# A change to a kernel

A Trainium2 kernel in raw Bass. Each change is traced through the code before it is run; then its result is given, and at the end why.

## The inputs

From the reference program:

~~~python
kernel_name = 'mk_adaln_ffn_d1_seqx_r4_1817b6'
~~~

The reference program's inputs, by name, type and shape:

~~~text
x: float32 [8, 256, 1024]
itok_B_0_7: int32 [8]
L0_cond_W: float32 [1024, 1024]
L0_cond_Wr: float32 [8, 1024]
L0_cond_A: float32 [8, 16, 1024]
L0_cond_B: float32 [8, 1024, 16]
L0_ffn_weight: float32 [1024, 1024]
L0_ffn_bias: float32 [1024]
L0_ffn_centroids: float32 [64, 1024]
L0_ffn_assignments: int32 [1024]
~~~

## The kernel

This version passes the check below. Parts that the changes do not touch are left out, as marked.

~~~python
from contextlib import ExitStack
import concourse.bass as bass
from concourse import mybir
ALU = mybir.AluOpType
ACT = mybir.ActivationFunctionType
AX_X = mybir.AxisListType.X
F32 = mybir.dt.float32
F32R = mybir.dt.float32r
BF16 = mybir.dt.bfloat16
I32 = mybir.dt.int32
U32 = mybir.dt.uint32
P = 128
HALF = 512
QUARTER = HALF // 2
LANG_BIAS = 5.0
SCALING = 2.0
THRESHOLD = 0.01
TEMPERATURE = 0.1
NB, S, D, O, FO = 8, 256, 1024, 1024, 1024
E, R, C = 8, 16, 64
ER = E * R
NT = NB * S // P
NPAIR = NT // 2
KD = D // P
KO = O // P
KG = KD + 1
KH = KD // 2
AW = ER + E
AWG = AW + C
LO_A = AWG + C
LO_END = LO_A + AW
A1 = (HALF - C) // 2
A2 = (HALF - A1) // 2
PIECES = 4
JP = KO // PIECES
NQ = 4
STEPS = [(0, 1), (1, 2), (2, 3), (3, 4), (4, 6), (6, 8)]
R11, R21, R22, T1, T2, T3, T4 = range(7)
S1, S2, S3, S4 = range(4)
ROUTER_STEPS = 13
SOFT_STEPS = 8
WARM_UP = 19
BANK_G = [3, 2]
BANK_AW = [0, 4]
BANK_HGT = 6
BANK_X, BANK_Y, BANK_V, BANK_W = range(4)
def adaln_ffn_kernel(nc, x, xt, ids, w9, wq, awt, v1, v2, bias, assign, out):
    x_t = x.rearrange("b s d -> (b s) d")
    out_t = out.rearrange("b s d -> (b s) d")
    with ExitStack() as ctx:
        def sb(name, shape, dt, stack=ctx):
            return stack.enter_context(nc.sbuf_tensor(name, shape, dt))
        def sb_split(name, shape, stack=ctx):
            with nc.sbuf_tensor(name + "_raw", shape, F32) as raw:
                pass
            return raw, sb(name + "_lo", shape, F32R, stack)
        def sem(name):
            return ctx.enter_context(nc.semaphore(name))
# ... lines 59 to 98 left out
        gb3_raw, gb3_lo = sb_split("gb3", [P, 3, HALF])
# ... lines 100 to 135 left out
        sl_a_hi = sb("sl_a_hi", [P, KD, P], F32R)
# ... lines 137 to 142 left out
        ps = ctx.enter_context(nc.psum_tensor("ps", [P, 8, HALF], F32))
        def ps_aw(n):
            at = BANK_AW[n % 2]
            return ps[:, at:at + 2, :]
# ... lines 147 to 162 left out
        w_landed = [sem(f"w_landed{b}") for b in range(2)]
        w_hi_done = sem("w_hi_done")
        w_split = sem("w_split")
# ... lines 166 to 171 left out
        setup_step = sem("setup_step")
        g_ready = sem("g_ready")
        g_evicted = sem("g_evicted")
        cent_split = sem("cent_split")
        t_step = sem("t_step")
        t_made = sem("t_made")
        r_hi = sem("r_hi")
        t_hi = sem("t_hi")
        gop_split = sem("gop_split")
        gbd_made = sem("gbd_made")
# ... lines 182 to 207 left out
        sa_hi = sem("sa_hi")
# ... lines 209 to 227 left out
        sum21 = sem("sum21")
        sum22 = sem("sum22")
        based = [sem(f"based{c}") for c in range(2)]
        masked = [sem(f"masked{c}") for c in range(2)]
        result = [sem(f"result{c}") for c in range(2)]
        block = ctx.enter_context(nc.Block())
        W9 = list(range(KG)) + list(range(1, KG)) + [0]
        def w_count(q):
            return q - NQ + 1
        def bank_of(m):
            return NQ + m if m < NQ else BANK_G[(m + 1) % 2]
        def blocks_before(q):
            return q + 1 if q < KG else KG + 2 * (q - KG) + 2
        def chunk_number(n, c):
            return KG + 2 * n + c + 1
        @block.sync
        def _(sp):
            def flat(tile):
                return tile.rearrange("p k t -> p (k t)")
            def load_w(q):
                b = q % 2
                if q <= KG:
                    if q >= NQ + 2:
                        sp.wait_ge(w_split, w_count(q - 2))
                    sp.dma_start(flat(wraw[b][:]), w9[W9[q]]).then_inc(w_landed[b], 16)
                else:
                    sp.wait_ge(g_ready, blocks_before(q - 2))
                    sp.dma_start(flat(w_in_place[b][:]), w9[W9[q]]).then_inc(w_landed[b], 16)
            def load_xt(c, tile):
                sp.dma_start(flat(xt_raw[c][:]), xt[tile]).then_inc(xt_landed[c], 16)
            def load_first(p):
                j0, j1 = STEPS[p]
                at = slice(j0 * HALF, j1 * HALF)
                sp.dma_start(flat(vt1_raw[:, j0:j1, :]), v1[:, at]).then_inc(v1_landed[p], 16)
                sp.dma_start(flat(wq_raw[:, j0:j1, :]), wq[:, at]).then_inc(wq_landed[p], 16)
            def load_v2(p):
                sp.dma_start(flat(vt2_raw[:, JP * p:JP * p + JP, :]), v2[p]).then_inc(v2_landed[p], 16)
            def load_nat(i, c):
                s = i % 2
                if i >= 2:
                    sp.wait_ge(out_stored[s][c], 16 * (i // 2))
                sp.dma_start(nat[s][c][:], x_t[(2 * i + c) * P:(2 * i + c + 1) * P, :]).then_inc(nat_landed[s][c], 16)
            def store(i, c):
                s = i % 2
                sp.wait_ge(result[c], i + 1)
                sp.dma_start(out_t[(2 * i + c) * P:(2 * i + c + 1) * P, :], nat[s][c][:]).then_inc(out_stored[s][c], 16)
            for p in range(len(STEPS)):
                load_first(p)
            load_w(4)
            load_w(5)
            sp.dma_start(flat(awt_raw[:]), awt).then_inc(awt_landed, 16)
            sp.dma_start(ids_raw[:], ids.partition_broadcast(P)).then_inc(ids_landed, 16)
            sp.dma_start(as_raw[:], assign.partition_broadcast(C)).then_inc(assign_landed, 16)
            load_w(6)
            load_w(7)
            sp.wait_ge(g_ready, NQ)
            for p in range(PIECES):
                load_v2(p)
            load_w(8)
            load_w(9)
            load_xt(0, 0)
            load_xt(1, 1)
            load_w(10)
            for n in range(1, NPAIR):
                sp.wait_ge(aw_ready[0], n)
                load_xt(0, 2 * n)
                load_w(n + KG + 1)
                sp.wait_ge(aw_ready[1], n)
                load_xt(1, 2 * n + 1)
            sp.wait_ge(aw_ready[0], NPAIR)
            load_xt(0, 0)
            sp.wait_ge(aw_ready[1], NPAIR)
            load_xt(1, 1)
            sp.dma_start(bias_row[:], bias.partition_broadcast(P)).then_inc(bias_landed, 16)
            sp.wait_ge(g_ready, blocks_before(2 * KG - 1))
            for i in range(2):
                for c in range(2):
                    load_nat(i, c)
            for i in range(NPAIR):
                if i + 1 < NPAIR:
                    sp.wait_ge(s_made, i + 1)
                    sp.wait_ge(sa_split, i + 1)
                    load_xt(0, 2 * i + 2)
                    sp.wait_ge(s22_split, i + 1)
                    load_xt(1, 2 * i + 3)
                if i >= 1:
# ... lines 314 to 319 left out
            store(i, 1)
            parts = [slice(HALF, FO), slice(0, QUARTER), slice(QUARTER, HALF)]
            for n, cols in enumerate(parts):
                sp.wait_ge(result[0], i + 2 + n)
                sp.dma_start(out_t[2 * i * P:(2 * i + 1) * P, cols],
                             nat[i % 2][0][:, cols]).then_inc(out_stored[i % 2][0], 16)
            for s in range(2):
                for c in range(2):
                    sp.wait_ge(out_stored[s][c], 16 * (NPAIR // 2 + (2 if s == i % 2 and c == 0 else 0)))
        @block.gpsimd
        def _(pool):
            nc.gpsimd.memset(ident[:], 0.0).then_inc(const_ready, 1)
            pool.wait_ge(const_ready, 1)
            nc.gpsimd.affine_select(out=ident[:], in_=ident[:], compare_op=ALU.not_equal, fill=1.0, base=0,
                                    pattern=[[-1, P]], channel_multiplier=1).then_inc(const_ready, 1)
            nc.gpsimd.iota(iota8[:], [[1, E]], base=0, channel_multiplier=0,
                           allow_small_or_imprecise_dtypes=True).then_inc(const_ready, 1)
            nc.gpsimd.iota(pidx[:], [[0, 1]], base=0, channel_multiplier=1,
                           allow_small_or_imprecise_dtypes=True).then_inc(const_ready, 1)
            nc.gpsimd.memset(ones_b[:], 1.0).then_inc(const_ready, 1)
        def raw_of(kb, cols):
            at = slice(R11, T3 + 1, T3) if kb % 2 == 0 else slice(R21, R22 + 1)
            return gop_raw[:, at, kb // 2, cols]
        def chunk_cols(c):
            return slice(A1 + c * A2, A1 + (c + 1) * A2)
        @block.scalar
        def _(act):
            def copy(dst, src):
                return nc.scalar.activation(dst, src, ACT.Copy)
            def split_w(q):
                b = q % 2
                if q >= NQ + 2:
                    act.wait_ge(g_ready, blocks_before(q - 2))
                act.wait_ge(w_landed[b], 16 * ((q - NQ) // 2 + 1))
                copy(w_hi[b][:], (wraw if q <= KG else w_in_place)[b][:]).then_inc(w_hi_done, 1)
            def split_first(p):
                j = slice(*STEPS[p])
                act.wait_ge(v1_landed[p], 16)
                copy(vt1_hi[:, j, :], vt1_raw[:, j, :]).then_inc(v1_hi, 1)
                act.wait_ge(wq_landed[p], 16)
                copy(wq_hi[:, j, :], wq_raw[:, j, :]).then_inc(wq_hi_done, 1)
            def split_v2(p):
                act.wait_ge(v2_landed[p], 16)
                j = slice(JP * p, JP * p + JP)
                copy(vt2_hi[:, j, :], vt2_raw[:, j, :]).then_inc(v2_hi, 1)
            def r_part(jj, cols, number):
                act.wait_ge(g_evicted, number)
                copy(gop_hi_r[:, :, jj, cols], gop_raw[:, 0:3, jj, cols]).then_inc(r_hi, 1)
            def t_part(jj):
                act.wait_ge(t_made, KH + jj + 1)
                copy(gop_hi_t[:, :, jj, :], gop_raw[:, T1:T4 + 1, jj, :]).then_inc(t_hi, 1)
            for p in range(len(STEPS)):
                split_first(p)
            split_w(4)
            split_w(5)
            def split_x(c, n):
                act.wait_ge(xt_landed[c], 16 * (n + 1))
                if n == 0:
                    act.wait_ge(w_split, w_count(KD + c))
                else:
                    act.wait_ge(aw_ready[c], n)
                copy(xt_hi[c][:], xt_raw[c][:]).then_inc(xt_hi_done[c], 1)
            for m in range(KG):
                if m == KD:
                    split_x(0, 0)
                    split_x(1, 0)
                elif m >= NQ:
                    split_w(m + 2)
                act.wait_ge(g_ready, m + 1)
                src = ps[:, bank_of(m), :]
                halves = src[:, 0:2 * A1].rearrange("p (h f) -> p h f", h=2)
                copy(gb3_raw[:, 0:2, 0:A1] if m == 0 else raw_of(m - 1, slice(0, A1)), halves)
                copy(gb[:, 0:C] if m == 0 else aw[:, m - 1, AW:AWG], src[:, 2 * A1:HALF]).then_inc(g_evicted, 1)
                if NQ <= m < NQ + PIECES:
                    split_v2(m - NQ)
                if m == 3:
                    act.wait_ge(awt_landed, 16)
                    copy(aw[:, :, 0:AW], awt_raw[:]).then_inc(awt_hi, 1)
                if m == KD:
                    split_w(m + 2)
                if m >= 2 and m % 2 == 0:
                    r_part(m // 2 - 1, slice(0, A1), m + 1)
            def evict(n, c):
                act.wait_ge(g_ready, chunk_number(n, c))
                halves = ps[:, BANK_G[c], 0:2 * A2].rearrange("p (h f) -> p h f", h=2)
                copy(raw_of(n, chunk_cols(c)) if n < KD else gb3_raw[:, 0:2, chunk_cols(c)],
                     halves).then_inc(g_evicted, 1)
            def take_rest(n):
                for c in range(2):
                    act.wait_ge(aw_ready[c], n + 1)
                if n >= 1:
                    act.wait_ge(router, ROUTER_STEPS * (n - 1) + 6)
                copy(aw_rest[:], ps_aw(n)[:, :, LO_A:LO_END]).then_inc(rest_taken, 1)
            def router_exp(n):
                act.wait_ge(router, ROUTER_STEPS * n + 5)
                nc.scalar.activation(e2[:], diff[:], ACT.Exp).then_inc(e2_ready, 1)
            def keep_hgt(n):
                act.wait_ge(hgt_ready, n + 1)
                if n == 0:
                    act.wait_ge(setup_step, 7)
                copy(hgt_all[:, 2 * n * P:(2 * n + 2) * P], ps_hgt).then_inc(hgt_stored, 1)
                if n >= 1:
                    act.wait_ge(logits_ready, n)
                copy(hgt_hi[:], ps_hgt).then_inc(hgt_hi_done, 1)
            def softmax_exp(n):
                act.wait_ge(logits_ready, n + 1)
                if n >= 1:
                    act.wait_ge(soft, SOFT_STEPS * n)
                copy(hits[:], ps_aw(n)[:, :, AWG:LO_A]).then_inc(logits_rest, 1)
                act.wait_ge(soft, SOFT_STEPS * n + 3)
                for c in range(2):
                    nc.scalar.activation(ex[:, c, :], hits[:, c, :], ACT.Exp, bias=negb[:, c:c + 1],
                                         scale=1.0 / TEMPERATURE, accum_out=esum[:, c:c + 1]).then_inc(exp_done, 1)
            for n in range(NPAIR):
                if n >= 1:
                    split_x(0, n)
                    take_rest(n - 1)
                    if n >= 2 and n % 2 == 0:
                        r_part(n // 2 - 1, slice(A1, HALF), chunk_number(n - 1, 1))
                    elif n >= 2:
                        t_part(n // 2 - 1)
                    router_exp(n - 1)
                evict(n, 0)
                if n >= 1:
                    split_x(1, n)
                    keep_hgt(n - 1)
                    split_w(n + KG + 1)
                evict(n, 1)
                if n >= 1:
                    softmax_exp(n - 1)
            def keep(dst, bank, i, free, kept):
                if i >= 1:
                    act.wait_ge(free, i)
                copy(u[:, dst, :], ps[:, 4 * (i % 2) + bank, :]).then_inc(kept, 1)
            def hi_a(i):
                act.wait_ge(xt_landed[0], 16 * (NPAIR + i + 1))
                if i == 0:
                    act.wait_ge(g_ready, blocks_before(2 * KG - 2))
                else:
                    act.wait_ge(l1_used, i)
                copy(sl_a_hi[:], xt_raw[0][:]).then_inc(sa_hi, 1)
            def hi_22(i):
                act.wait_ge(xt_landed[1], 16 * (NPAIR + i + 1))
                if i == 0:
                    act.wait_ge(g_ready, blocks_before(2 * KG - 1))
                else:
                    act.wait_ge(l22_used, i)
                copy(sl_22_hi[:], xt_raw[1][:, 1::2, :]).then_inc(s22_hi, 1)
            def hi_s(i):
                act.wait_ge(s_made, i + 1)
                act.wait_ge(w_bank, 2 * i)
                copy(sl_s_hi[:], s_raw[:]).then_inc(ss_hi, 1)
            def first_hi_s():
                act.wait_ge(g_ready, blocks_before(2 * KG - 1))
                act.wait_ge(s_step, 3)
                copy(sl_s_hi[:, 0:2], s_raw[:, 0:2]).then_inc(s12_hi, 1)
                act.wait_ge(s_made, 1)
                copy(sl_s_hi[:, 2:4], s_raw[:, 2:4]).then_inc(ss_hi, 1)
            def hi_hgm(i):
                if i == 0:
                    act.wait_ge(aw_ready[1], NPAIR)
                if i >= 2:
                    act.wait_ge(w_bank, 2 * (i - 1))
                copy(hgm_hi[i % 2][:], hgt_all[:, 2 * i * P:(2 * i + 2) * P]).then_inc(hgm_hi_done, 1)
            hi_a(0)
            r_part(KH - 1, slice(A1, HALF), chunk_number(KD - 1, 1))
            take_rest(NPAIR - 1)
            t_part(KH - 1)
            router_exp(NPAIR - 1)
            evict(KD, 0)
            hi_hgm(0)
            evict(KD, 1)
            hi_22(0)
            keep_hgt(NPAIR - 1)
            for i in range(NPAIR):
                if i == 0:
                    first_hi_s()
                else:
                    hi_s(i)
                act.wait_ge(x_bank, 3 * i + 1)
                keep(0, BANK_X, i, result[0], p1_kept)
                if i == 0:
                    act.wait_ge(gbd_made, 1)
                    copy(gb3_hi[:], gb3_raw[:]).then_inc(gb3_hi_done, 1)
                    hi_a(1)
                    softmax_exp(NPAIR - 1)
                elif i + 1 < NPAIR:
                    hi_a(i + 1)
                    hi_22(i + 1)
# ... lines 509 to 518 left out
                if i == 0:
                    act.wait_ge(mask_ready, 1)
                    copy(mask_row[:].rearrange("p (c f) -> p c f", c=2), ps[:, 6:8, :]).then_inc(mask_done, 1)
        @block.vector
        def _(dve):
            def rest(dst, src, hi):
                return nc.vector.tensor_tensor(dst, src, hi.bitcast(F32), ALU.subtract)
            def minus(dst, a, b):
                return nc.vector.tensor_tensor(dst, a, b, ALU.subtract)
            def split_w(q):
                b = q % 2
                dve.wait_ge(w_hi_done, w_count(q))
                rest(w_lo[b][:], (wraw if q <= KG else w_in_place)[b][:], w_hi[b][:]).then_inc(w_split, 1)
            def split_first(p):
                j = slice(*STEPS[p])
                dve.wait_ge(v1_hi, p + 1)
                rest(vt1_lo[:, j, :], vt1_raw[:, j, :], vt1_hi[:, j, :]).then_inc(v1_split, 1)
                dve.wait_ge(wq_hi_done, p + 1)
                rest(wq_lo[:, j, :], wq_raw[:, j, :], wq_hi[:, j, :]).then_inc(wq_split, 1)
            def split_v2(p):
                dve.wait_ge(v2_hi, p + 1)
                j = slice(JP * p, JP * p + JP)
                rest(vt2_lo[:, j, :], vt2_raw[:, j, :], vt2_hi[:, j, :]).then_inc(v2_split, 1)
            def t_sums(k, jj, cols, number):
                g = gop_raw[:, :, jj, cols]
                dve.wait_ge(g_evicted, number)
                minus(g[:, T1, :], g[:, T3, :], g[:, R11, :]).then_inc(t_step, 1)
                dve.wait_ge(t_step, 3 * k + 1)
                minus(g[:, T3, :], g[:, R22, :], g[:, T3, :]).then_inc(t_step, 1)
                minus(g[:, T2, :], g[:, R22, :], g[:, T1, :]).then_inc(t_step, 1)
                dve.wait_ge(t_step, 3 * k + 3)
                minus(g[:, T4, :], g[:, T2, :], g[:, R21, :]).then_inc(t_made, 1)
            def r_rest(k, jj, cols):
                dve.wait_ge(t_made, k + 1)
                dve.wait_ge(r_hi, k + 1)
                rest(gop_lo[:, 0:3, jj, cols], gop_raw[:, 0:3, jj, cols], gop_hi_r[:, :, jj, cols]).then_inc(gop_split, 1)
            def t_rest(jj, of):
                at = slice(T1 + of.start, T1 + of.stop)
                dve.wait_ge(t_hi, jj + 1)
                rest(gop_lo[:, at, jj, :], gop_raw[:, at, jj, :], gop_hi_t[:, of, jj, :]).then_inc(gop_split, 1)
            for p in range(len(STEPS)):
                split_first(p)
            split_w(4)
            split_w(5)
            def split_x(c, n):
                dve.wait_ge(xt_hi_done[c], n + 1)
                rest(xt_lo[c][:], xt_raw[c][:], xt_hi[c][:]).then_inc(xt_split[c], 1)
            def set_up():
                dve.wait_ge(const_ready, 5)
                dve.wait_ge(ids_landed, 16)
                dve.wait_ge(assign_landed, 16)
                nc.vector.memset(hit_sum[:], 0.0).then_inc(setup_step, 1)
                nc.vector.tensor_tensor(lang_bias[:], ids_raw[:].unsqueeze(2).broadcast_to([P, NB, E]),
                                        iota8[:].unsqueeze(1).broadcast_to([P, NB, E]),
                                        ALU.is_equal).then_inc(setup_step, 1)
                nc.vector.tensor_scalar(as_neg[:], as_raw[:], 0.0, float(C), ALU.is_lt, ALU.mult).then_inc(setup_step, 1)
                dve.wait_ge(setup_step, 3)
                nc.vector.tensor_scalar(lang_bias[:], lang_bias[:], LANG_BIAS, None, ALU.mult).then_inc(setup_step, 1)
                nc.vector.tensor_tensor(as_neg[:], as_raw[:], as_neg[:], ALU.add).then_inc(setup_step, 1)
                dve.wait_ge(setup_step, 5)
                nc.vector.tensor_scalar(as_neg[:], as_neg[:], 0.0, float(C - 1), ALU.max, ALU.min).then_inc(setup_step, 1)
                dve.wait_ge(setup_step, 6)
                nc.vector.tensor_scalar(onehot_a[:], as_neg[:], pidx[0:C, :], None, ALU.is_equal).then_inc(setup_step, 1)
            for m in range(KG):
                if m == KD:
                    split_x(0, 0)
                    split_x(1, 0)
                elif m >= NQ:
                    split_w(m + 2)
                dve.wait_ge(g_evicted, m + 1)
                cent = ps[:, bank_of(m), 2 * A1:HALF]
                if m == 0:
                    rest(gb[:, C:2 * C], cent, gb[:, 0:C]).then_inc(cent_split, 1)
                else:
                    rest(aw[:, m - 1, AWG:LO_A], cent, aw[:, m - 1, AW:AWG]).then_inc(cent_split, 1)
                if NQ <= m < NQ + PIECES:
                    split_v2(m - NQ)
                if m == 3:
                    dve.wait_ge(awt_hi, 1)
                    rest(aw[:, :, LO_A:LO_END], awt_raw[:], aw[:, :, 0:AW]).then_inc(awt_split, 1)
                if m == 3:
                    set_up()
                if m == KD:
                    split_w(m + 2)
                if m >= 2 and m % 2 == 0:
                    t_sums(m // 2 - 1, m // 2 - 1, slice(0, A1), m + 1)
                    r_rest(m // 2 - 1, m // 2 - 1, slice(0, A1))
            def route(n):
                base = ROUTER_STEPS * n
                sums = ps_aw(n)
                dve.wait_ge(rest_taken, n + 1)
                nc.vector.tensor_tensor(rl[:], sums[:, :, ER:AW], aw_rest[:, :, ER:AW], ALU.add).then_inc(router, 1)
                dve.wait_ge(router, base + 1)
                nc.vector.tensor_tensor(rl[:], rl[:], lang_bias[:, n:n + 1, :].broadcast_to([P, 2, E]),
                                        ALU.add).then_inc(router, 1)
                dve.wait_ge(router, base + 2)
                for c in range(2):
                    nc.vector.max(m8[:, c, :], rl[:, c, :]).then_inc(router, 1)
                dve.wait_ge(router, base + 4)
                nc.vector.tensor_tensor(diff[:].unsqueeze(2), m8[:, :, 1:2], m8[:, :, 0:1],
                                        ALU.subtract).then_inc(router, 1)
                nc.vector.tensor_tensor(hg[:], sums[:, :, 0:ER], aw_rest[:, :, 0:ER], ALU.add).then_inc(router, 1)
                for c in range(2):
                    nc.vector.max_index(idx8[:, c, :], m8[:, c, :], rl[:, c, :]).then_inc(router, 1)
                dve.wait_ge(router, base + 8)
                nc.vector.tensor_tensor(pick[:], iota8[:].unsqueeze(1).unsqueeze(1).broadcast_to([P, 2, 2, E]),
                                        idx8[:, :, 0:2].unsqueeze(3).broadcast_to([P, 2, 2, E]),
                                        ALU.is_equal).then_inc(router, 1)
                dve.wait_ge(e2_ready, n + 1)
                nc.vector.tensor_scalar(den[:], e2[:], 1.0, 1.0 / SCALING, ALU.add, ALU.mult).then_inc(router, 1)
                dve.wait_ge(router, base + 10)
                nc.vector.reciprocal(wts[:, :, 0], den[:]).then_inc(router, 1)
                dve.wait_ge(router, base + 11)
                nc.vector.tensor_tensor(wts[:, :, 1], wts[:, :, 0], e2[:], ALU.mult).then_inc(router, 1)
                dve.wait_ge(router, base + 12)
                nc.vector.tensor_tensor(pick[:], pick[:], wts[:].unsqueeze(3).broadcast_to([P, 2, 2, E]),
                                        ALU.mult).then_inc(router, 1)
                dve.wait_ge(router, base + 13)
                nc.vector.tensor_tensor(gates[:], pick[:, :, 0, :], pick[:, :, 1, :],
                                        ALU.add).then_inc(gates_ready, 1)
                dve.wait_ge(gates_ready, n + 1)
                nc.vector.tensor_tensor(hg[:].rearrange("p c (e r) -> p c e r", r=R),
                                        hg[:].rearrange("p c (e r) -> p c e r", r=R),
                                        gates[:].unsqueeze(3).broadcast_to([P, 2, E, R]),
                                        ALU.mult).then_inc(hg_ready, 1)
            def split_hgt(n):
                dve.wait_ge(hgt_hi_done, n + 1)
                rest(hgt_lo[:], hgt_all[:, 2 * n * P:(2 * n + 2) * P], hgt_hi[:]).then_inc(hgt_split, 1)
            def softmax_max(n):
                base = SOFT_STEPS * n
                dve.wait_ge(logits_rest, n + 1)
                nc.vector.tensor_tensor(hits[:], ps_aw(n)[:, :, AW:AWG], hits[:], ALU.add).then_inc(soft, 1)
                dve.wait_ge(soft, base + 1)
                nc.vector.tensor_reduce(mx[:], hits[:], AX_X, ALU.max).then_inc(soft, 1)
                dve.wait_ge(soft, base + 2)
                nc.vector.tensor_scalar(negb[:], mx[:], -1.0 / TEMPERATURE, None, ALU.mult).then_inc(soft, 1)
            def softmax_hits(n):
                base = SOFT_STEPS * n
                dve.wait_ge(exp_done, 2 * n + 2)
                nc.vector.reciprocal(rsum[:], esum[:]).then_inc(soft, 1)
                dve.wait_ge(soft, base + 4)
                for c in range(2):
                    nc.vector.tensor_scalar(hits[:, c, :], ex[:, c, :], rsum[:, c:c + 1], THRESHOLD,
                                            ALU.mult, ALU.is_gt).then_inc(soft, 1)
                dve.wait_ge(soft, base + 6)
                nc.vector.tensor_reduce(qsel[:, 2 * n:2 * n + 2], hits[:], AX_X, ALU.max).then_inc(soft, 1)
                nc.vector.tensor_tensor(hit_sum[:], hit_sum[:], hits[:], ALU.add).then_inc(soft, 1)
            for n in range(1, NPAIR):
                split_x(0, n)
                route(n - 1)
                jj = n // 2 - 1
                if n >= 2 and n % 2 == 0:
                    t_sums(KH + jj, jj, slice(A1, HALF), chunk_number(n - 1, 1))
                elif n >= 2:
                    t_rest(jj, slice(0, 4))
                split_hgt(n - 1)
                split_x(1, n)
                split_w(n + KG + 1)
                if n >= 2 and n % 2 == 0:
                    r_rest(KH + jj, jj, slice(A1, HALF))
                softmax_max(n - 1)
                softmax_hits(n - 1)
            def s_sums(i):
                for c in range(2):
                    dve.wait_ge(xt_landed[c], 16 * (NPAIR + i + 1))
                if i >= 1:
                    dve.wait_ge(ss_split, i)
                else:
                    for c in range(2):
                        dve.wait_ge(aw_ready[c], NPAIR)
                l11, l12 = xt_raw[0][:, 0::2, :], xt_raw[0][:, 1::2, :]
                l21, l22 = xt_raw[1][:, 0::2, :], xt_raw[1][:, 1::2, :]
                nc.vector.tensor_tensor(s_raw[:, S1], l21, l22, ALU.add).then_inc(s_step, 1)
                minus(s_raw[:, S3], l11, l21).then_inc(s_step, 1)
                dve.wait_ge(s_step, 3 * i + 1)
                minus(s_raw[:, S2], s_raw[:, S1], l11).then_inc(s_step, 1)
                dve.wait_ge(s_step, 3 * i + 3)
                minus(s_raw[:, S4], l12, s_raw[:, S2]).then_inc(s_made, 1)
            def rest_a(i):
                dve.wait_ge(sa_hi, i + 1)
                rest(sl_a_lo[:], xt_raw[0][:], sl_a_hi[:]).then_inc(sa_split, 1)
            def rest_22(i):
                dve.wait_ge(s22_hi, i + 1)
                rest(sl_22_lo[:], xt_raw[1][:, 1::2, :], sl_22_hi[:]).then_inc(s22_split, 1)
            def rest_s(i):
                dve.wait_ge(ss_hi, i + 1)
                rest(sl_s_lo[:], s_raw[:], sl_s_hi[:]).then_inc(ss_split, 1)
            def rest_hgm(i):
                dve.wait_ge(hgm_hi_done, i + 1)
                rest(hgm_lo[i % 2][:], hgt_all[:, 2 * i * P:(2 * i + 2) * P], hgm_hi[i % 2][:]).then_inc(hgm_split, 1)
            t_sums(2 * KH - 1, KH - 1, slice(A1, HALF), chunk_number(KD - 1, 1))
            r_rest(2 * KH - 1, KH - 1, slice(A1, HALF))
            rest_a(0)
            route(NPAIR - 1)
            rest_22(0)
            t_rest(KH - 1, slice(3, 4))
            s_sums(0)
            split_hgt(NPAIR - 1)
            t_rest(KH - 1, slice(0, 2))
            dve.wait_ge(s12_hi, 1)
            rest(sl_s_lo[:, 0:2], s_raw[:, 0:2], sl_s_hi[:, 0:2]).then_inc(s12_split, 1)
            dve.wait_ge(g_evicted, chunk_number(KD, 1))
            minus(gb3_raw[:, 2, :], gb3_raw[:, 1, :], gb3_raw[:, 0, :]).then_inc(gbd_made, 1)
            t_rest(KH - 1, slice(2, 3))
            dve.wait_ge(ss_hi, 1)
            rest(sl_s_lo[:, 2:4], s_raw[:, 2:4], sl_s_hi[:, 2:4]).then_inc(ss_split, 1)
            rest_hgm(0)
            dve.wait_ge(gb3_hi_done, 1)
            rest(gb3_lo[:], gb3_raw[:], gb3_hi[:]).then_inc(gb3_split, 1)
            def bank(i, b):
                return ps[:, 4 * (i % 2) + b, :]
            def add11(i):
                dve.wait_ge(y_bank, i + 1)
                dve.wait_ge(p1_kept, i + 1)
                nc.vector.tensor_tensor(u[:, 0, :], bank(i, BANK_Y), u[:, 0, :], ALU.add).then_inc(sum11, 1)
            def add12(i):
                dve.wait_ge(w_bank, 2 * i + 2)
                dve.wait_ge(u2_kept, i + 1)
                nc.vector.tensor_tensor(u[:, 1, :], bank(i, BANK_W), u[:, 1, :], ALU.add).then_inc(sum12, 1)
            def add22(i):
                dve.wait_ge(p5_kept, i + 1)
                dve.wait_ge(u3_kept, i + 1)
                nc.vector.tensor_tensor(u[:, 3, :], bank(i, BANK_X), u[:, 3, :], ALU.add).then_inc(sum22, 1)
            def add21(i):
                dve.wait_ge(v_bank, i + 1)
                dve.wait_ge(u3_kept, i + 1)
                minus(u[:, 2, :], u[:, 2, :], bank(i, BANK_V)).then_inc(sum21, 1)
            def base(i, c, cols=slice(0, FO)):
                at = nat[i % 2][c][:, cols]
                dve.wait_ge(nat_landed[i % 2][c], 16 * (i // 2 + 1))
                nc.vector.scalar_tensor_tensor(out=at, in0=bias_row[:, cols], scalar=qsel[:, 2 * i + c:2 * i + c + 1],
                                               in1=at, op0=ALU.mult, op1=ALU.add).then_inc(based[c], 1)
            def mask(i, c):
                w = u[:, 2 * c:2 * c + 2, :].rearrange("p h f -> p (h f)")
                first, second = (sum11, sum12) if c == 0 else (sum21, sum22)
                dve.wait_ge(first, i + 1)
                dve.wait_ge(second, i + 1)
                nc.vector.scalar_tensor_tensor(out=w, in0=w, scalar=qsel[:, 2 * i + c:2 * i + c + 1], in1=mask_row[:],
                                               op0=ALU.mult, op1=ALU.mult).then_inc(masked[c], 1)
            def finish(i, c):
                w = u[:, 2 * c:2 * c + 2, :].rearrange("p h f -> p (h f)")
                at = nat[i % 2][c][:]
                dve.wait_ge(masked[c], i + 1)
                dve.wait_ge(based[c], i + 1)
                nc.vector.tensor_tensor(at, w, at, ALU.add).then_inc(result[c], 1)
# ... lines 764 to 818 left out
            i = NPAIR - 1
            f1, f2 = slice(0, HALF), slice(HALF, FO)
            at = nat[i % 2][0]
            q0 = qsel[:, 2 * i:2 * i + 1]
            def masked_to(dst, src, cols):
                return nc.vector.scalar_tensor_tensor(out=dst, in0=src, scalar=q0, in1=mask_row[:, cols],
                                                      op0=ALU.mult, op1=ALU.mult)
            base(i, 0)
# ... lines 827 to 849 left out
        def _(pe):
            def three(dst, l_hi, l_lo, r_hi, r_lo, start, stop):
                nc.tensor.matmul(dst, l_hi, r_hi, start=start, stop=False, skip_group_check=True)
                nc.tensor.matmul(dst, l_hi, r_lo, start=False, stop=False, skip_group_check=True)
                return nc.tensor.matmul(dst, l_lo, r_hi, start=False, stop=stop, skip_group_check=True)
            pe.wait_ge(const_ready, 2)
            for _ in range(WARM_UP):
                nc.tensor.transpose(ps[:, 0, 0:P], ident[:], ident[:])
            def first(m, left, j, right, start=False, stop=False):
                return nc.tensor.matmul(ps[:, bank_of(m), :], left[:, j, m * P:(m + 1) * P], right[:, j, :],
                                        start=start, stop=stop, skip_group_check=True)
            pe.wait_ge(v1_hi, 1)
            pe.wait_ge(wq_hi_done, 1)
            for m in range(NQ):
                first(m, wq_hi, 0, vt1_hi, start=True)
            pe.wait_ge(v1_split, 1)
            for m in range(NQ):
                first(m, wq_hi, 0, vt1_lo)
            pe.wait_ge(wq_split, 1)
            for m in range(NQ):
                first(m, wq_lo, 0, vt1_hi)
            for p in range(1, len(STEPS)):
                pe.wait_ge(v1_split, p + 1)
                pe.wait_ge(wq_split, p + 1)
                for m in range(NQ):
                    for j in range(*STEPS[p]):
                        first(m, wq_hi, j, vt1_hi)
                        first(m, wq_hi, j, vt1_lo)
                        last = first(m, wq_lo, j, vt1_hi, stop=j == KO - 1)
                    if p == len(STEPS) - 1:
                        last.then_inc(g_ready, 1)
            for m in range(NQ, KG):
                b = m % 2
                if m >= NQ + 2:
                    pe.wait_ge(cent_split, m - 1)
                pe.wait_ge(w_split, w_count(m))
                for j in range(KO):
                    last = three(ps[:, bank_of(m), :], w_hi[b][:, j, :], w_lo[b][:, j, :], vt1_hi[:, j, :], vt1_lo[:, j, :],
                                 j == 0, j == KO - 1)
                last.then_inc(g_ready, 1)
            def chunk(n, c):
                q = KG + n
                b = q % 2
                if c == 0:
                    pe.wait_ge(w_split, w_count(q))
                if n == 0:
                    pe.wait_ge(cent_split, KD + c)
                    pe.wait_ge(v2_split, PIECES)
                else:
                    pe.wait_ge(g_evicted, chunk_number(n - 1, c))
                cols = slice(2 * A2 * c, 2 * A2 * (c + 1))
                for j in range(KO):
                    last = three(ps[:, BANK_G[c], 0:2 * A2], w_hi[b][:, j, :], w_lo[b][:, j, :], vt2_hi[:, j, cols],
                                 vt2_lo[:, j, cols], j == 0, j == KO - 1)
                last.then_inc(g_ready, 1)
            def token_product(c, n):
                pe.wait_ge(xt_split[c], n + 1)
                if n == 0:
                    pe.wait_ge(awt_split, 1)
                    pe.wait_ge(cent_split, KG)
                if n >= 2:
                    pe.wait_ge(exp_done, 2 * n - 2)
# ... lines 912 to 944 left out
            def right(op):
                return (gop_hi_r, op) if op <= R22 else (gop_hi_t, op - T1)
            def product(i, bank, left, op, start, stop=True):
                hi, at = right(op)
                dst = ps[:, 4 * (i % 2) + bank, :]
                for k in range(KH):
                    l_hi, l_lo = left(k)
                    last = three(dst, l_hi, l_lo, hi[:, at, k, :], gop_lo[:, op, k, :], start and k == 0,
                                 stop and k == KH - 1)
                return last
            def lora(i, bank, c, half):
                t = slice(c * P, (c + 1) * P)
                return three(ps[:, 4 * (i % 2) + bank, :], hgm_hi[i % 2][:, t], hgm_lo[i % 2][:, t],
                             gb3_hi[:, half, :], gb3_lo[:, half, :], False, True)
            def l11(k):
                return sl_a_hi[:, 2 * k, :], sl_a_lo[:, 2 * k, :]
            def l12(k):
                return sl_a_hi[:, 2 * k + 1, :], sl_a_lo[:, 2 * k + 1, :]
            def l22(k):
                return sl_22_hi[:, k, :], sl_22_lo[:, k, :]
            def s_of(s):
                return lambda k: (sl_s_hi[:, s, k, :], sl_s_lo[:, s, k, :])
            def hit_counts():
                pe.wait_ge(hit_ready, 1)
                for c in range(2):
                    last = nc.tensor.matmul(ps[0:C, 7, 0:P], hit_b[:, c, :], ones_b[:], start=(c == 0), stop=(c == 1))
                last.then_inc(count_ready, 1)
            def column_mask():
                pe.wait_ge(csel_ready, 1)
                for c in range(2):
                    last = nc.tensor.matmul(ps[:, 6 + c, :], csel[:], onehot_a[:, c * HALF:(c + 1) * HALF],
                                            start=True, stop=True)
                last.then_inc(mask_ready, 1)
            def lora11(i):
                pe.wait_ge(hgm_split, i + 1)
                lora(i, BANK_Y, 0, 0).then_inc(y_bank, 1)
            def lora21(i):
                lora(i, BANK_V, 1, 2).then_inc(v_bank, 1)
            for i in range(NPAIR - 1):
                pe.wait_ge(sa_split, i + 1)
                if i == 0:
                    pe.wait_ge(gop_split, 3 * KH - 1)
                if i == 1:
                    pe.wait_ge(exp_done, 2 * NPAIR)
# ... lines 989 to 999 left out
                if i == 0:
                    pe.wait_ge(gop_split, 3 * KH)
                if i == 1:
                    pe.wait_ge(mask_done, 1)
# ... lines 1004 to 1010 left out
                if i == 0:
                    pe.wait_ge(gop_split, 3 * KH + 1)
                    pe.wait_ge(s12_split, 1)
                else:
# ... lines 1015 to 1020 left out
                if i == 0:
                    pe.wait_ge(gb3_split, 1)
                    lora11(0)
                    lora21(0)
                    pe.wait_ge(gop_split, 3 * KH + 2)
                    pe.wait_ge(ss_split, 1)
                pe.wait_ge(u2_kept, i + 1)
# ... lines 1028 to 1066 left out
_INS = ["x", "xt", "itok_B_0_7", "w9", "wq", "awt", "v1", "v2", "L0_ffn_bias", "L0_ffn_assignments"]
# ... lines 1068 to 1073 left out
    def turned(v):
        v = v.reshape(v.shape[0], PIECES, JP, P).transpose(1, 3, 2, 0)
        return v.reshape(PIECES, P, -1)
    def both(lo, hi):
        return [V[lo:hi], V[HALF + lo:HALF + hi]]
    v1 = turned(np.concatenate(both(0, A1) + [cent], 0)).transpose(1, 0, 2).reshape(P, KO * HALF)
    v2 = turned(np.concatenate(both(A1, A1 + A2) + both(A1 + A2, HALF), 0))
    w9 = np.concatenate([b, w], 0)
    wq = w9[0:NQ].reshape(NQ, P, KO, P).transpose(1, 2, 0, 3).reshape(P, KO * NQ * P)
    return {"xt": xt, "w9": w9, "wq": wq, "awt": awt, "v1": v1, "v2": v2}
def kernel(**inputs):
# ... lines 1085 to 1092 left out
    for name in _INS:
        a = np.ascontiguousarray(given[name])
        arrays[f"in_{name}"] = a
        args.append(nc.dram_tensor(f"in_{name}", a.shape, mybir.dt.from_np(a.dtype), kind="ExternalInput").ap())
    shape = given["x"].shape
    out = nc.dram_tensor("out_0", shape, F32, kind="ExternalOutput").ap()
# ... lines 1099 to 1102 left out
~~~

## The check

Each version is built for the chip and then run in the instruction-level simulator with its race detector on. The run must end, and the outputs must be finite and agree with the reference within bounds. A version can fail by a data race, a semaphore race, a deadlock, NaN or inf, wrong values, a read of memory that it has not written, or a refusal by the build. The simulator fills memory that was never written with NaN and refuses most reads of bytes that still belong to an earlier tile.

## Change 1, to the kernel above

~~~diff
--- before.py
+++ after.py
@@ -231,28 +231,33 @@
         masked = [sem(f"masked{c}") for c in range(2)]
         result = [sem(f"result{c}") for c in range(2)]
         block = ctx.enter_context(nc.Block())
-        W9 = list(range(KG)) + list(range(1, KG)) + [0]
-        def w_count(q):
-            return q - NQ + 1
+        def w_count(m):
+            return m - NQ + 1
+        def w_again(n):
+            return w_count(KD) + max(n - 1, 0)
+        def w_loads(n):
+            return 16 * (3 - n % 2 + n // 2)
+        def row_of(n):
+            return KD - 1 - n
         def bank_of(m):
             return NQ + m if m < NQ else BANK_G[(m + 1) % 2]
-        def blocks_before(q):
-            return q + 1 if q < KG else KG + 2 * (q - KG) + 2
+        def made_after(n):
+            return KG + 2 * n + 2
         def chunk_number(n, c):
             return KG + 2 * n + c + 1
         @block.sync
         def _(sp):
             def flat(tile):
                 return tile.rearrange("p k t -> p (k t)")
-            def load_w(q):
-                b = q % 2
-                if q <= KG:
-                    if q >= NQ + 2:
-                        sp.wait_ge(w_split, w_count(q - 2))
-                    sp.dma_start(flat(wraw[b][:]), w9[W9[q]]).then_inc(w_landed[b], 16)
-                else:
-                    sp.wait_ge(g_ready, blocks_before(q - 2))
-                    sp.dma_start(flat(w_in_place[b][:]), w9[W9[q]]).then_inc(w_landed[b], 16)
+            def load_w(m):
+                b = (m + 1) % 2
+                if m >= NQ + 2:
+                    sp.wait_ge(w_split, w_count(m - 2))
+                sp.dma_start(flat(wraw[b][:]), w9[m]).then_inc(w_landed[b], 16)
+            def load_w_again(n):
+                b = (n + 1) % 2
+                sp.wait_ge(g_ready, made_after(n - 2))
+                sp.dma_start(flat(w_in_place[b][:]), w9[KD - n]).then_inc(w_landed[b], 16)
             def load_xt(c, tile):
                 sp.dma_start(flat(xt_raw[c][:]), xt[tile]).then_inc(xt_landed[c], 16)
             def load_first(p):
@@ -284,14 +289,12 @@
             for p in range(PIECES):
                 load_v2(p)
             load_w(8)
-            load_w(9)
             load_xt(0, 0)
             load_xt(1, 1)
-            load_w(10)
             for n in range(1, NPAIR):
                 sp.wait_ge(aw_ready[0], n)
                 load_xt(0, 2 * n)
-                load_w(n + KG + 1)
+                load_w_again(n + 1)
                 sp.wait_ge(aw_ready[1], n)
                 load_xt(1, 2 * n + 1)
             sp.wait_ge(aw_ready[0], NPAIR)
@@ -299,7 +302,7 @@
             sp.wait_ge(aw_ready[1], NPAIR)
             load_xt(1, 1)
             sp.dma_start(bias_row[:], bias.partition_broadcast(P)).then_inc(bias_landed, 16)
-            sp.wait_ge(g_ready, blocks_before(2 * KG - 1))
+            sp.wait_ge(g_ready, made_after(KD))
             for i in range(2):
                 for c in range(2):
                     load_nat(i, c)
@@ -346,12 +349,16 @@
         def _(act):
             def copy(dst, src):
                 return nc.scalar.activation(dst, src, ACT.Copy)
-            def split_w(q):
-                b = q % 2
-                if q >= NQ + 2:
-                    act.wait_ge(g_ready, blocks_before(q - 2))
-                act.wait_ge(w_landed[b], 16 * ((q - NQ) // 2 + 1))
-                copy(w_hi[b][:], (wraw if q <= KG else w_in_place)[b][:]).then_inc(w_hi_done, 1)
+            def split_w(m):
+                b = (m + 1) % 2
+                if m >= NQ + 2:
+                    act.wait_ge(g_ready, m - 1)
+                act.wait_ge(w_landed[b], 16 * ((m - NQ) // 2 + 1))
+                copy(w_hi[b][:], wraw[b][:]).then_inc(w_hi_done, 1)
+            def split_w_again(n):
+                b = (n + 1) % 2
+                act.wait_ge(w_landed[b], w_loads(n))
+                copy(w_hi[b][:], w_in_place[b][:]).then_inc(w_hi_done, 1)
             def split_first(p):
                 j = slice(*STEPS[p])
                 act.wait_ge(v1_landed[p], 16)
@@ -365,8 +372,8 @@
             def r_part(jj, cols, number):
                 act.wait_ge(g_evicted, number)
                 copy(gop_hi_r[:, :, jj, cols], gop_raw[:, 0:3, jj, cols]).then_inc(r_hi, 1)
-            def t_part(jj):
-                act.wait_ge(t_made, KH + jj + 1)
+            def t_part(k, jj):
+                act.wait_ge(t_made, KH + k + 1)
                 copy(gop_hi_t[:, :, jj, :], gop_raw[:, T1:T4 + 1, jj, :]).then_inc(t_hi, 1)
             for p in range(len(STEPS)):
                 split_first(p)
@@ -375,7 +382,7 @@
             def split_x(c, n):
                 act.wait_ge(xt_landed[c], 16 * (n + 1))
                 if n == 0:
-                    act.wait_ge(w_split, w_count(KD + c))
+                    act.wait_ge(w_split, w_count(KD - 1 + c))
                 else:
                     act.wait_ge(aw_ready[c], n)
                 copy(xt_hi[c][:], xt_raw[c][:]).then_inc(xt_hi_done[c], 1)
@@ -383,7 +390,7 @@
                 if m == KD:
                     split_x(0, 0)
                     split_x(1, 0)
-                elif m >= NQ:
+                elif NQ <= m < KD - 1:
                     split_w(m + 2)
                 act.wait_ge(g_ready, m + 1)
                 src = ps[:, bank_of(m), :]
@@ -395,14 +402,12 @@
                 if m == 3:
                     act.wait_ge(awt_landed, 16)
                     copy(aw[:, :, 0:AW], awt_raw[:]).then_inc(awt_hi, 1)
-                if m == KD:
-                    split_w(m + 2)
                 if m >= 2 and m % 2 == 0:
                     r_part(m // 2 - 1, slice(0, A1), m + 1)
             def evict(n, c):
                 act.wait_ge(g_ready, chunk_number(n, c))
                 halves = ps[:, BANK_G[c], 0:2 * A2].rearrange("p (h f) -> p h f", h=2)
-                copy(raw_of(n, chunk_cols(c)) if n < KD else gb3_raw[:, 0:2, chunk_cols(c)],
+                copy(raw_of(row_of(n), chunk_cols(c)) if n < KD else gb3_raw[:, 0:2, chunk_cols(c)],
                      halves).then_inc(g_evicted, 1)
             def take_rest(n):
                 for c in range(2):
@@ -435,15 +440,15 @@
                     split_x(0, n)
                     take_rest(n - 1)
                     if n >= 2 and n % 2 == 0:
-                        r_part(n // 2 - 1, slice(A1, HALF), chunk_number(n - 1, 1))
+                        r_part(row_of(n - 1) // 2, slice(A1, HALF), chunk_number(n - 1, 1))
                     elif n >= 2:
-                        t_part(n // 2 - 1)
+                        t_part(n // 2 - 1, row_of(n - 2) // 2)
                     router_exp(n - 1)
                 evict(n, 0)
                 if n >= 1:
                     split_x(1, n)
                     keep_hgt(n - 1)
-                    split_w(n + KG + 1)
+                    split_w_again(n + 1)
                 evict(n, 1)
                 if n >= 1:
                     softmax_exp(n - 1)
@@ -454,14 +459,14 @@
             def hi_a(i):
                 act.wait_ge(xt_landed[0], 16 * (NPAIR + i + 1))
                 if i == 0:
-                    act.wait_ge(g_ready, blocks_before(2 * KG - 2))
+                    act.wait_ge(g_ready, made_after(KD - 1))
                 else:
                     act.wait_ge(l1_used, i)
                 copy(sl_a_hi[:], xt_raw[0][:]).then_inc(sa_hi, 1)
             def hi_22(i):
                 act.wait_ge(xt_landed[1], 16 * (NPAIR + i + 1))
                 if i == 0:
-                    act.wait_ge(g_ready, blocks_before(2 * KG - 1))
+                    act.wait_ge(g_ready, made_after(KD))
                 else:
                     act.wait_ge(l22_used, i)
                 copy(sl_22_hi[:], xt_raw[1][:, 1::2, :]).then_inc(s22_hi, 1)
@@ -470,7 +475,7 @@
                 act.wait_ge(w_bank, 2 * i)
                 copy(sl_s_hi[:], s_raw[:]).then_inc(ss_hi, 1)
             def first_hi_s():
-                act.wait_ge(g_ready, blocks_before(2 * KG - 1))
+                act.wait_ge(g_ready, made_after(KD))
                 act.wait_ge(s_step, 3)
                 copy(sl_s_hi[:, 0:2], s_raw[:, 0:2]).then_inc(s12_hi, 1)
                 act.wait_ge(s_made, 1)
@@ -482,9 +487,9 @@
                     act.wait_ge(w_bank, 2 * (i - 1))
                 copy(hgm_hi[i % 2][:], hgt_all[:, 2 * i * P:(2 * i + 2) * P]).then_inc(hgm_hi_done, 1)
             hi_a(0)
-            r_part(KH - 1, slice(A1, HALF), chunk_number(KD - 1, 1))
+            r_part(0, slice(A1, HALF), chunk_number(KD - 1, 1))
             take_rest(NPAIR - 1)
-            t_part(KH - 1)
+            t_part(KH - 1, 0)
             router_exp(NPAIR - 1)
             evict(KD, 0)
             hi_hgm(0)
@@ -525,10 +530,14 @@
                 return nc.vector.tensor_tensor(dst, src, hi.bitcast(F32), ALU.subtract)
             def minus(dst, a, b):
                 return nc.vector.tensor_tensor(dst, a, b, ALU.subtract)
-            def split_w(q):
-                b = q % 2
-                dve.wait_ge(w_hi_done, w_count(q))
-                rest(w_lo[b][:], (wraw if q <= KG else w_in_place)[b][:], w_hi[b][:]).then_inc(w_split, 1)
+            def split_w(m):
+                b = (m + 1) % 2
+                dve.wait_ge(w_hi_done, w_count(m))
+                rest(w_lo[b][:], wraw[b][:], w_hi[b][:]).then_inc(w_split, 1)
+            def split_w_again(n):
+                b = (n + 1) % 2
+                dve.wait_ge(w_hi_done, w_again(n))
+                rest(w_lo[b][:], w_in_place[b][:], w_hi[b][:]).then_inc(w_split, 1)
             def split_first(p):
                 j = slice(*STEPS[p])
                 dve.wait_ge(v1_hi, p + 1)
@@ -552,9 +561,9 @@
                 dve.wait_ge(t_made, k + 1)
                 dve.wait_ge(r_hi, k + 1)
                 rest(gop_lo[:, 0:3, jj, cols], gop_raw[:, 0:3, jj, cols], gop_hi_r[:, :, jj, cols]).then_inc(gop_split, 1)
-            def t_rest(jj, of):
+            def t_rest(k, jj, of):
                 at = slice(T1 + of.start, T1 + of.stop)
-                dve.wait_ge(t_hi, jj + 1)
+                dve.wait_ge(t_hi, k + 1)
                 rest(gop_lo[:, at, jj, :], gop_raw[:, at, jj, :], gop_hi_t[:, of, jj, :]).then_inc(gop_split, 1)
             for p in range(len(STEPS)):
                 split_first(p)
@@ -583,7 +592,7 @@
                 if m == KD:
                     split_x(0, 0)
                     split_x(1, 0)
-                elif m >= NQ:
+                elif NQ <= m < KD - 1:
                     split_w(m + 2)
                 dve.wait_ge(g_evicted, m + 1)
                 cent = ps[:, bank_of(m), 2 * A1:HALF]
@@ -598,8 +607,6 @@
                     rest(aw[:, :, LO_A:LO_END], awt_raw[:], aw[:, :, 0:AW]).then_inc(awt_split, 1)
                 if m == 3:
                     set_up()
-                if m == KD:
-                    split_w(m + 2)
                 if m >= 2 and m % 2 == 0:
                     t_sums(m // 2 - 1, m // 2 - 1, slice(0, A1), m + 1)
                     r_rest(m // 2 - 1, m // 2 - 1, slice(0, A1))
@@ -666,16 +673,15 @@
             for n in range(1, NPAIR):
                 split_x(0, n)
                 route(n - 1)
-                jj = n // 2 - 1
                 if n >= 2 and n % 2 == 0:
-                    t_sums(KH + jj, jj, slice(A1, HALF), chunk_number(n - 1, 1))
+                    t_sums(KH + n // 2 - 1, row_of(n - 1) // 2, slice(A1, HALF), chunk_number(n - 1, 1))
                 elif n >= 2:
-                    t_rest(jj, slice(0, 4))
+                    t_rest(n // 2 - 1, row_of(n - 2) // 2, slice(0, 4))
                 split_hgt(n - 1)
                 split_x(1, n)
-                split_w(n + KG + 1)
+                split_w_again(n + 1)
                 if n >= 2 and n % 2 == 0:
-                    r_rest(KH + jj, jj, slice(A1, HALF))
+                    r_rest(KH + n // 2 - 1, row_of(n - 1) // 2, slice(A1, HALF))
                 softmax_max(n - 1)
                 softmax_hits(n - 1)
             def s_sums(i):
@@ -706,20 +712,20 @@
             def rest_hgm(i):
                 dve.wait_ge(hgm_hi_done, i + 1)
                 rest(hgm_lo[i % 2][:], hgt_all[:, 2 * i * P:(2 * i + 2) * P], hgm_hi[i % 2][:]).then_inc(hgm_split, 1)
-            t_sums(2 * KH - 1, KH - 1, slice(A1, HALF), chunk_number(KD - 1, 1))
-            r_rest(2 * KH - 1, KH - 1, slice(A1, HALF))
+            t_sums(2 * KH - 1, 0, slice(A1, HALF), chunk_number(KD - 1, 1))
+            r_rest(2 * KH - 1, 0, slice(A1, HALF))
             rest_a(0)
             route(NPAIR - 1)
             rest_22(0)
-            t_rest(KH - 1, slice(3, 4))
+            t_rest(KH - 1, 0, slice(3, 4))
             s_sums(0)
             split_hgt(NPAIR - 1)
-            t_rest(KH - 1, slice(0, 2))
+            t_rest(KH - 1, 0, slice(0, 2))
             dve.wait_ge(s12_hi, 1)
             rest(sl_s_lo[:, 0:2], s_raw[:, 0:2], sl_s_hi[:, 0:2]).then_inc(s12_split, 1)
             dve.wait_ge(g_evicted, chunk_number(KD, 1))
             minus(gb3_raw[:, 2, :], gb3_raw[:, 1, :], gb3_raw[:, 0, :]).then_inc(gbd_made, 1)
-            t_rest(KH - 1, slice(2, 3))
+            t_rest(KH - 1, 0, slice(2, 3))
             dve.wait_ge(ss_hi, 1)
             rest(sl_s_lo[:, 2:4], s_raw[:, 2:4], sl_s_hi[:, 2:4]).then_inc(ss_split, 1)
             rest_hgm(0)
@@ -879,7 +885,7 @@
                     if p == len(STEPS) - 1:
                         last.then_inc(g_ready, 1)
             for m in range(NQ, KG):
-                b = m % 2
+                b = (m + 1) % 2
                 if m >= NQ + 2:
                     pe.wait_ge(cent_split, m - 1)
                 pe.wait_ge(w_split, w_count(m))
@@ -888,10 +894,9 @@
                                  j == 0, j == KO - 1)
                 last.then_inc(g_ready, 1)
             def chunk(n, c):
-                q = KG + n
-                b = q % 2
+                b = (n + 1) % 2
                 if c == 0:
-                    pe.wait_ge(w_split, w_count(q))
+                    pe.wait_ge(w_split, w_again(n))
                 if n == 0:
                     pe.wait_ge(cent_split, KD + c)
                     pe.wait_ge(v2_split, PIECES)
~~~

### Trace

1. Hunk by hunk, no judgement yet.
 - Helpers: `W9` and `blocks_before` go; `w_again`, `w_loads`, `row_of` and `made_after` arrive; `w_count` keeps its formula.
 - Sync: `load_w(m)` uses slot `(m + 1) % 2` of `wraw`. `load_w_again(n)` fills `w_in_place` from `w9[KD - n]`. Loads 9 and 10 go, and the loop calls `load_w_again(n + 1)`. The wait before `load_nat` is renamed.
 - Scalar: `split_w` and `split_w_again`; `t_part(k, jj)`; the `split_x` wait; splits 9 and 10 dropped; `evict`, `r_part` and `t_part` rows reversed; `hi_a`, `hi_22` and `first_hi_s` waits renamed.
 - Vector: the same splits, plus `t_rest(k, jj, of)` and reversed row indices for `t_sums` and `r_rest`.
 - Tensor: slot parity in the block loop and in `chunk`; `chunk` waits on `w_again(n)`.

2. Which weights does each chunk need? Constants: KD = 8, KG = 9, NQ = 4, KH = 4. In the host code `w9 = np.concatenate([b, w], 0)`, so `w9[m]` is row block m-1 for m >= 1. Chunk n must therefore use `w9[row_of(n) + 1]` = `w9[8 - n]`. Chunk 2: `w9[6]`, row 5, and `row_of(2)` = 5. Chunk 7: `w9[1]`, row 0. Chunk 8: `w9[0]`, evicted to `gb3_raw`. These agree with `load_w_again`.

3. Chunks 0 and 1 have no load at all; what is in their slots? Block 8 sits in slot (8+1)%2 = 1 and block 7 in slot 0. Chunk 0 reads slot 1, chunk 1 slot 0. The needed blocks are `w9[8]` and `w9[7]`, which are exactly those. Both `w_hi` and `w_lo` must survive. The next writer of slot 1 is `load_w_again(2)` and of slot 0 `load_w_again(3)`; step 5 takes their order.

4. `w_landed` values. Slot 1 takes m = 4, 6, 8 at 16, 32, 48; slot 0 takes m = 5, 7 at 16, 32. `16 * ((m - NQ) // 2 + 1)` gives 16, 16, 32, 32, 48 for m = 4..8. Then `w_loads(2)` = 16*(3+1) = 64 on slot 1, `w_loads(3)` = 16*(3-1+1) = 48 on slot 0, `w_loads(8)` = 16*7 = 112 (three loads, then n = 2, 4, 6, 8: the seventh). All match. The Trainium skill's DMA page warns that two transfers in flight on one semaphore can fill each other's count. `load_w(6)` waits `w_split` 1, after load 4 was consumed; `load_w(7)` waits 2, `load_w(8)` waits 3. `load_w_again(2)` waits `g_ready` 11, after block 8. No two loads of one slot are in flight together.

5. Can a reload overwrite operands still in use? `made_after(n - 2)` for n = 2 is 9 + 0 + 2 = 11. Blocks give 9 increments, chunk 0's two halves 10 and 11. So chunk 0 is finished with slot 1. For n = 3 it is 13, chunk 1 finished; for n = 8, 23, chunk 6 finished. `split_w_again` lost its explicit `g_ready` wait on the scalar engine; is `w_hi` safe? It waits for the load, which was issued after that count. Moreover in trip n = 1 the preceding `evict(1, 0)` waits `chunk_number(1, 0)` = 12, above 11; trip n = 2 waits 14, above 13. The vector side waits `w_hi_done`, so its write follows too.

6. Split counts. `split_w` runs for m = 4, 5, then 6, 7, 8 from loop trips 4, 5, 6 (`NQ <= m < KD - 1`): five in all. `w_count(8)` = 5. `w_again(0)` = `w_again(1)` = 5, `w_again(2)` = 6, `w_again(8)` = 12. Seven repeated splits follow in trips n = 1..7, ending at 12. `w_hi_done` is incremented in the same order. Chunk 1 waiting only 5 is right, since block 7 was split fourth.

7. Does the parity flip break whatever `split_x` protects? The old waits paired `xt_hi[0]` with the last reader of `wraw[0]` (q = 8) and `xt_hi[1]` with that of `wraw[1]` (q = 9). The new last readers are m = 7 in slot 0 and m = 8 in slot 1. `w_count(KD - 1 + c)` is 4 and 5, the matching splits. The pairing survives on either engine.

8. First loads of tokens: `load_xt(0, 0)` used to be issued after `load_w(9)`, which waited `w_split` 4. It now follows `load_w(8)`, which waits 3. Is anything under `xt_raw` released only by the fourth split? The allocations are in omitted lines. Before the load the queue has still waited `g_ready` 4 and `w_split` 3; the third split follows `set_up` and the `awt` remainder in vector order. Nothing printed ties `xt_raw` to block 7's split, so no fault is shown, only a small residue. The removed `load_w(10)` wait is superseded by `aw_ready[0]` in the loop.

9. Row pairs. Chunks 0, 1 evict rows 7, 6, both index `kb // 2` = 3. Trip n = 2 calls `r_part(row_of(1) // 2)` = 3 and `t_sums(4, 3, ..., chunk_number(1, 1))` with count 13, both rows present. n = 4 gives 2, n = 6 gives 1, and the tail uses 0 after chunk 7. `raw_of` still places even rows in R11 and T3, odd rows in R21 and R22, so the pair is complete whichever arrives first.

10. T halves. n = 3: `t_part(0, 3)` waits `t_made` 5: four first-half sums plus pair 3's second half. n = 5: k = 1, index 2, count 6. n = 7: k = 2, index 1. Tail: k = 3, index 0, count 8. `t_rest` waits `t_hi` k + 1 = 1, 2, 3, 4 in the same order, and uses the same index. `t_step` waits go by k = 4..7 in issue order, so 3k+1 and 3k+3 still match. Could a wrong index be left with k? `r_rest(KH + n // 2 - 1, row_of(n - 1) // 2, ...)` separates them correctly.

11. Does the tensor engine assume that index 3 arrives last? `gop_split` after the eleventh increment covers every R remainder: 4 first halves, trips 2 to 7 giving 6, then the tail `r_rest`. The three T rests of trips 3, 5, 7 are among these 11. Twelve covers T4, 13 T1 and T2, 14 T3. Each wait is by operand and covers all k, so the tail pair being 0 instead of 3 does not matter to `product`, which walks all `KH`.

12. Ends: `made_after(7)` = 25 and `made_after(8)` = 27. The old `blocks_before(16)` = 9+14+2 = 25 and `blocks_before(17)` = 27. The handover to `sl_a_hi` and its peers is unchanged, with chunk slot parity equal to the old (9+n)%2.

13. Deadlock: `load_w_again(n + 1)` waits 9+2n, the value the old call waited, at the same place. The scalar and vector repeats stand where their predecessors stood. In trip KD, `split_x(1, 0)` needs the fifth split, issued by the vector engine in trip 6, before it.
 The order of chunks on the tensor engine is in omitted lines (token_product partly); the new waits on chunks 0 and 1 are weaker, so they add no cycle.

14. Weighing. Every count and index resolves, and reuse of blocks 7 and 8 holds the same data. The riskiest new access is chunk 1 reading `w_hi[0]` and `w_lo[0]` left from block 7; `sp.wait_ge(g_ready, made_after(n - 2))` closes it, as no write to slot 0 precedes count 13. The earlier token load is the remaining doubt. The forecast is a pass.

Verdict before the run: it passes the check (chance of passing: 91 in 100).

### Result

The version passed the check. It also gave the right result on a Trainium2 chip.

## Why change 1 passed

A near version failed with a data race:

~~~text
RaceCondition: Single-core race (core 0)
WRITE(sl_a_hi) without proper synchronization with prior op READ(w0_hi) which is PE instruction #919, but this WRITE is only synchronized with PE instructions through #901.
Prior Instruction I-2710 :  PE Matmult out=[dt.float32@ps_set+1536:[[4096, 128], [1, 288]]] in=[dt.float32r@vt2_lo_set:[[4608, 128], [1, 288]], dt.float32r@w0_hi_set:[[1024, 128], [1, 128]]] start_tensor_calc=False stop_tensor_calc=False tile_size=(128, 128) tile_position=(0, 0) 
[cut]
~~~

From that version to this one (the hunks that bear on the fault; one other is left out):

~~~diff
--- before.py
+++ after.py
@@ -251,10 +251,10 @@
                 return tile.rearrange("p k t -> p (k t)")
             def load_w(m):
-                b = m % 2
+                b = (m + 1) % 2
                 if m >= NQ + 2:
                     sp.wait_ge(w_split, w_count(m - 2))
                 sp.dma_start(flat(wraw[b][:]), w9[m]).then_inc(w_landed[b], 16)
             def load_w_again(n):
-                b = n % 2
+                b = (n + 1) % 2
                 sp.wait_ge(g_ready, made_after(n - 2))
                 sp.dma_start(flat(w_in_place[b][:]), w9[KD - n]).then_inc(w_landed[b], 16)
@@ -351,5 +351,5 @@
                 return nc.scalar.activation(dst, src, ACT.Copy)
             def split_w(m):
-                b = m % 2
+                b = (m + 1) % 2
                 if m >= NQ + 2:
                     act.wait_ge(g_ready, m - 1)
@@ -357,5 +357,5 @@
                 copy(w_hi[b][:], wraw[b][:]).then_inc(w_hi_done, 1)
             def split_w_again(n):
-                b = n % 2
+                b = (n + 1) % 2
                 act.wait_ge(w_landed[b], w_loads(n))
                 copy(w_hi[b][:], w_in_place[b][:]).then_inc(w_hi_done, 1)
@@ -532,9 +532,9 @@
                 return nc.vector.tensor_tensor(dst, a, b, ALU.subtract)
             def split_w(m):
-                b = m % 2
+                b = (m + 1) % 2
                 dve.wait_ge(w_hi_done, w_count(m))
                 rest(w_lo[b][:], wraw[b][:], w_hi[b][:]).then_inc(w_split, 1)
             def split_w_again(n):
-                b = n % 2
+                b = (n + 1) % 2
                 dve.wait_ge(w_hi_done, w_again(n))
                 rest(w_lo[b][:], w_in_place[b][:], w_hi[b][:]).then_inc(w_split, 1)
@@ -886,5 +886,5 @@
                         last.then_inc(g_ready, 1)
             for m in range(NQ, KG):
-                b = m % 2
+                b = (m + 1) % 2
                 if m >= NQ + 2:
                     pe.wait_ge(cent_split, m - 1)
@@ -895,5 +895,5 @@
                 last.then_inc(g_ready, 1)
             def chunk(n, c):
-                b = n % 2
+                b = (n + 1) % 2
                 if c == 0:
                     pe.wait_ge(w_split, w_again(n))
~~~

The riskiest place is the handover from the last chunk's weights to the slab tiles. `hi_a(0)` writes `sl_a_hi` after `act.wait_ge(g_ready, made_after(KD - 1))`. That is 9 + 14 + 2 = 25, the end of chunk 7, while chunk 8 is still to run (26 and 27). The write is therefore safe only if chunk 8 does not read the bytes under `sl_a_hi`.

With `b = (n + 1) % 2` chunk 8 reads slot 1 and chunk 7 slot 0, the same parity as the old `q = KG + n`, `q % 2`. The other early slab copies, `hi_22(0)` and `first_hi_s`, wait for 27.

The near version had `b = n % 2`, so chunk 8 read slot 0. Its message reports a WRITE to `sl_a_hi` against a READ of `w0_hi`, so the two share bytes; the `sb` call of `sl_a_hi` is printed, but the allocation of `w0_hi` is left out. The matmul goes to `ps_set+1536`, bank 3, with 288 columns = `2 * A2`, which is `chunk(n, 0)`. The message gives no n, but the wait for 25 in `hi_a(0)` covers chunks 0 to 7, so the read that it leaves open is chunk 8's.

The rule, from message and code: a buffer that another engine overwrites needs a wait that covers its readers through the last one. The loads, both splits and the block loop flip with `chunk`, which keeps blocks 8 and 7 where chunks 0 and 1 read them.

The trace in hindsight. Step 12 decided it: `made_after(7)` = 25 and `made_after(8)` = 27 equal the old values, and the slot parity equals (9+n)%2. It did not say that chunk 8 in slot 0 would race with `sl_a_hi`, and step 14 ranked chunk 1's read as riskiest; the near run points to the end of the chunk sequence.

Step 8 left the earlier `load_xt(0, 0)` open because allocations are left out; the pass settles it for the simulator's race detector. Step 13 leaned on the left-out order of chunks on the tensor engine; the run ended, so no deadlock arose there.

To carry over. When a change renumbers double-buffered slots, check which slot the last trip reads against each later tile that reuses those bytes, and check that the wait before that tile's write covers that last read.
